# A change to a kernel

A Trainium2 kernel in raw Bass. Each change is traced through the code before it is run; then its result is given, and at the end why.

## The inputs

From the reference program:

~~~python
kernel_name = 'mk_xattn_seq_d2_seqx_r4_b05c26'
~~~

The reference program's inputs, by name, type and shape:

~~~text
x: float32 [16, 512, 256]
ctx_1024: float32 [16, 1601, 256]
mask_BxSxS2_ik1: int32 [16, 512, 1601]
mask_1xS2_bf0: bool [1, 1601]
L0_xattn_Wq: float32 [256, 256]
L0_xattn_bq: float32 [256]
L0_xattn_Wk: float32 [256, 256]
L0_xattn_bk: float32 [256]
L0_xattn_Wv: float32 [256, 256]
L0_xattn_bv: float32 [256]
L0_xattn_Wo: float32 [256, 256]
L0_xattn_bo: float32 [256]
L0_xattn_ln_g: float32 [256]
L0_xattn_ln_b: float32 [256]
L1_xattn_m_norm_w: float32 [256]
L1_xattn_in_proj_w: float32 [256, 1288]
L1_xattn_conv_w: float32 [768, 4]
L1_xattn_conv_b: float32 [768]
L1_xattn_dt_bias: float32 [8]
L1_xattn_A_log: float32 [8]
L1_xattn_D_skip: float32 [8]
L1_xattn_gnorm_w: float32 [512]
L1_xattn_out_proj_w: float32 [512, 256]
L1_xattn_ca_ln_w: float32 [256]
L1_xattn_ca_ln_b: float32 [256]
L1_xattn_Wq: float32 [256, 256]
L1_xattn_Wk: float32 [256, 256]
L1_xattn_Wv: float32 [256, 256]
L1_xattn_Wo: float32 [256, 256]
~~~

## The kernel

This version passes the check below. Parts that the changes do not touch are left out, as marked.

~~~python
from contextlib import ExitStack
import concourse.bass as bass
from concourse import mybir
F32 = mybir.dt.float32
BF16 = mybir.dt.bfloat16
F32R = mybir.dt.float32r
I32 = mybir.dt.int32
U8 = mybir.dt.uint8
ALU = mybir.AluOpType
ACT = mybir.ActivationFunctionType
AX = mybir.AxisListType
P = 128
H0, HD0 = 16, 16
H1, HD1 = 8, 32
GH = 4
G0, G1 = H0 // GH, H1 // GH
# ... lines 17 to 19 left out
TAPS = 4
MASKED = -(2.0 ** 100)
PADDED = -(2.0 ** 120)
EPS = 1e-5
NPART = 3
# ... lines 25 to 33 left out
def xattn_mamba(nc, x, xt, ctxt, mask, maskt, mask1, wq0, bq0, wk0, bk0, wv0, bv0, wo0, bo0, ln_g, ln_b,
                norm_w, w_in, conv_w, conv_b, dt_bias, a_log, d_skip, gnorm_w, w_out, ca_w, ca_b,
                wq1, wk1, wv1, wo1, out):
    B, T, D = x.shape
    S = ctxt.shape[2]
    QT = T // P
    DT = D // P
# ... lines 41 to 46 left out
    CHUNKS = [(c, min(CW, SE - c)) for c in range(0, SE, CW)]
    KCH = [(c, min(CW, S - c)) for c in range(0, S, CW)]
    NC = len(CHUNKS)
# ... lines 50 to 52 left out
    RAW = GH * QT * NC
    NENT = G0 * (RAW + 1) + NC + 1
    NCOUNT = G0 * (RAW + 1)
# ... lines 56 to 62 stand in the diff
    DCONST = 16
    LEAD = 1
# ... lines 65 to 67 left out
    NROWS = GH + 1 + 3 + 2 * G1 + G0 - 1
    SPN = 7 + len(ATANH) + 2
    CORDER = [XT, XT + 1] + list(range(XT))
    with ExitStack() as ctx:
        def sb(name, shape, dt):
            return ctx.enter_context(nc.sbuf_tensor(name, shape, dt))
        def sem(name):
            return ctx.enter_context(nc.semaphore(name))
# ... lines 76 to 94 left out
        keep1_c = cols[:, 64:65]
        small = sb("small", [P, 4], F32)
        ident = sb("ident", [P, P], F32)
        identb = sb("identb", [P, P], BF16)
        upto = sb("upto", [P, P], F32)
        after = sb("after", [P, P], F32)
        ones = sb("ones", [P, P], F32)
        pick0 = sb("pick0", [P, 32], F32)
        pick1 = sb("pick1", [P, 32], F32)
        sel = sb("sel", [P, QT, P], F32)
        rsm = sb("rsm", [P, P], F32)
        neghalf = sb("neghalf", [P, 4], F32)
        ctxs = sb("ctxs", [P, DT, S], F32)
        xres = sb("xres", [P, QT, D], F32)
# ... lines 109 to 120 left out
        stats = sb("stats", [P, QT, 6], F32)
        moments = sb("moments", [P, QT, 2], F32)
        rstd = sb("rstd", [P, 3, QT], F32)
# ... lines 124 to 143 left out
        wq1_s = at("wq1_s", [P, DT, D], F32)
# ... lines 145 to 161 left out
        QS1 = [by_head(qst[:, 2 * g:2 * g + 2, :].rearrange("p a n -> p (a n)")) for g in range(G1)]
        base = place[0]
        PR = at("PR", [P, 2, GH, T], F32)
        q1hl = at_offset("q1hl", [P, DT, NPART1, T], F32R, base + GH * T * 4)
# ... lines 166 to 178 left out
        xs1 = zs[:, 0:2, :].rearrange("p a (b d) -> p (a b) d", d=D)
        xn = at("xn", [P, DT, T], F32)
# ... lines 181 to 207 left out
        ps = ctx.enter_context(nc.psum_tensor("ps", [P, 8, 512], F32))
# ... lines 209 to 218 left out
        s_proj = sem("s_proj")
# ... lines 220 to 226 left out
        s_slot = sem("s_slot")
        s_k1pad = sem("s_k1pad")
# ... lines 229 to 235 stand in the diff
        s_nm1 = sem("s_nm1")
        s_mrow1 = sem("s_mrow1")
        s_mload1 = [sem(f"s_mload1_{g}") for g in range(G1)]
        s_stack = [sem(f"s_stack{i}") for i in range(G0)]
        s_mload = [sem(f"s_mload{i}") for i in range(G0)]
# ... lines 241 to 305 left out
        s_h = sem("s_h")
        s_g = sem("s_g")
        s_g2 = sem("s_g2")
        s_op = sem("s_op")
        s_gr1 = sem("s_gr1")
        s_gr = sem("s_gr")
        s_blk = sem("s_blk")
        s_st1 = sem("s_st1")
        s_mom1 = sem("s_mom1")
        s_rstd1 = sem("s_rstd1")
        s_xs1 = sem("s_xs1")
        s_xst1 = sem("s_xst1")
        s_xn1 = sem("s_xn1")
        s_fin = sem("s_fin")
        s_out = sem("s_out")
        def alone(eng):
            eng.nop(nofuse=True)
        V_LN = (KT - 4) * 3 // 4 + 1
        V_IN = KT - 4 - V_LN
        PJ = []
        for layer in range(2):
            q = [(layer, "q", i) for i in range(DT)]
            k = [[(layer, "k", (i, c)) for c in range(NC)] for i in range(DT)]
            v = [(layer, "v", i) for i in range(KT)]
            if layer == 0:
                FRONT, BACK, V0 = q + k[0], k[1], v
# ... lines 332 to 338 stand in the diff
        NREST, NREST0 = len(rest_index), len(FRONT + BACK)
# ... lines 340 to 344 left out
        pj_bank = {}
        for n, item in enumerate(FRONT):
            pj_bank[item] = 6 + n % 2
        for item in V0:
# ... lines 349 to 356 stand in the diff
                ENTRIES.append(("raw", gi, k))
# ... lines 358 to 366 left out
        for kind, _, _ in ENTRIES:
# ... lines 368 to 389 left out
        ENTRIES1 = [("raw", 0, k) for k in range(UNITS)]
        ENTRIES1 += [("raw", 1, k) for k in range(4)] + [("turn", 0, 0)]
        ENTRIES1 += [("raw", 1, k) for k in range(4, UNITS)]
# ... lines 393 to 408 stand in the diff
            return 4 if gi == G0 - 1 and half == 1 and t % 2 == 1 else 2 * half
        PIECES = [(0, i, c, n) for i in range(QT) for c, n in KCH]
        PIECES += [(1, i, 0, T) for i in range(KT - 1)] + [(1, KT - 1, 0, T // 2), (1, KT - 1, T // 2, T // 2)]
# ... lines 412 to 414 left out
        def piece_dram(b, piece):
            kind, i, c, n = piece
            if kind == 0:
                return mask[b, i * P:(i + 1) * P, c:c + n], P, n
# ... lines 419 to 424 stand in the diff
            nload = 0
            for dst, src in (
# ... lines 427 to 432 left out
                (bv_s[:, :], bv0.unsqueeze(0).broadcast_to([P, D])),
                (bo_s[:, :], bo0.unsqueeze(0).broadcast_to([P, D])),
                (lng_s[:, :], ln_g.unsqueeze(0).broadcast_to([P, D])),
# ... lines 436 to 459 left out
            def load_pieces(b, bnext, lo, hi, first):
                for n in range(lo, hi):
                    src, rows, w = piece_dram(bnext, PIECES[n])
                    if not first or n >= 2:
                        sp.wait_ge(s_conv, n - 1 if first else (b + 1) * NPIECE + n - 1)
# ... lines 465 to 470 left out
            def stack(b, gi):
# ... lines 472 to 474 left out
                if gi == 0:
                    sp.dma_start(KS[0][KROWS:SROWS, :, :], krows.rearrange("r (h s) -> r h s", h=GH))\
                        .then_inc(s_stack[0], 16)
                for n, (kpart, qpart) in enumerate(TERMS):
                    sp.dma_start(KS[gi][HD0 * n:HD0 * (n + 1), :, 0:S], khl[p0:p0 + 64, kpart, 0:S])\
                        .then_inc(s_stack[gi], 16)
                for n, (kpart, qpart) in enumerate(TERMS):
                    sp.dma_start(QS[gi][HD0 * n:HD0 * (n + 1), :, :], qhl[p0:p0 + 64, blk, qpart, :])\
                        .then_inc(s_stack[gi], 16)
            def maxima_row(b, gi):
                sp.wait_ge(s_mrow, b * G0 + gi + 1)
                alone(sp)
                sp.dma_start(QS[gi][KROWS:SROWS, :, :], mrow[gi % 2][:, :]).then_inc(s_mload[gi], 16)
            def stack_k1(b, g, half):
                sp.wait_ge(s_restfree, rests(b, K1[NC * g + NC // 2 * (half + 1) - 1]) + 1)
                alone(sp)
                lo, hi = KHALF[half]
                for n, (kpart, qpart) in enumerate(TERMS1):
                    sp.dma_start(f(KS1[g][HD1 * n:HD1 * (n + 1), :, lo:hi]), f(khl1[:, kpart, lo:hi]))\
                        .then_inc(s_k1[g][half], 16)
            def rows_q1(b):
                sp.wait_ge(s_yp, LEAD + (b + 1) * QT)
# ... lines 497 to 509 stand in the diff
            sp.wait_ge(s_dconst, DCONST)
# ... lines 511 to 513 left out
            sp.dma_start(qrows1[0:NPART, :], vbuf[0:NPART, 0:GH * T]).then_inc(s_rows, 16)
            for h in range(2):
                sp.dma_start(qrows1[NPART:NPART + 1, h * GH * T // 2:(h + 1) * GH * T // 2], m1src[1:2, 0:GH * T // 2])\
                    .then_inc(s_rows, 16)
            sp.wait_ge(s_rows, 16 * (GH + 1 + 3))
            for g in range(G1):
# ... lines 520 to 522 left out
            sp.wait_ge(s_rows, 16 * (GH + 1 + 3 + 2 * G1))
# ... lines 524 to 533 left out
            with sp.Fori(0, B) as b:
                bn = (b + 1) % B
                sp.wait_ge(s_out, LEAD + b * 16 * QT)
                alone(sp)
                sp.dma_start(xres[:, :, :], x[b].rearrange("(i p) d -> p i d", p=P)).then_inc(s_x, 16)
# ... lines 539 to 548 left out
                for g in range(G1):
# ... lines 550 to 553 left out
                alone(sp)
                load_xt(bn)
                sp.wait_ge(s_vfree, (b + 1) * KT)
# ... lines 557 to 564 stand in the diff
                stack(b + 1, 0)
                load_pieces(b, bn, QT * NC, NPIECE, False)
                sp.wait_ge(s_pv, LEAD + b * NG * KT + G0 * KT + KT)
                alone(sp)
# ... lines 569 to 571 left out
                alone(sp)
                stack(b + 1, 2)
                for i in range(QT):
                    sp.wait_ge(s_fin, LEAD + b * QT + i + 1)
                    alone(sp)
                    sp.dma_start(out[b, i * P:(i + 1) * P, :], xres[:, i, :]).then_inc(s_out, 16)
            sp.wait_ge(s_out, LEAD + B * QT * 16)
            sp.wait_ge(s_ctx, (B + 1) * 16)
            sp.wait_ge(s_xt, (B + 1) * 16)
            sp.wait_ge(s_mload[0], LEAD + (B + 1) * 16)
            for gi in range(3):
                sp.wait_ge(s_stack[gi], LEAD + (B + 1) * STACK[gi])
        @block.gpsimd
        def _(pool):
            nc.gpsimd.memset(wo0_s[:, :, :], 0.0).then_inc(s_const, 1)
            nc.gpsimd.memset(ident[:, :], 0.0).then_inc(s_const, 1)
            nc.gpsimd.memset(ones[:, :], 1.0).then_inc(s_const, 1)
            nc.gpsimd.memset(pick0[:, :], 0.0).then_inc(s_const, 1)
            nc.gpsimd.memset(pick1[:, :], 0.0).then_inc(s_const, 1)
            nc.gpsimd.memset(sel[:, :, :], 0.0).then_inc(s_const, 1)
            nc.gpsimd.memset(neghalf[:, :], -0.5).then_inc(s_const, 1)
# ... lines 593 to 608 left out
            def convert(n, count):
                kind, i, c, w = PIECES[n]
# ... lines 611 to 661 left out
            with pool.Fori(0, B) as b:
# ... lines 663 to 667 left out
                for i in range(QT):
                    nc.gpsimd.tensor_tensor(xres[:, i, :], xres[:, i, :], bo_s[:, :], ALU.add).then_inc(s_xb, 1)
# ... lines 670 to 678 left out
                nc.gpsimd.tensor_scalar(rstd[:, 0, :], moments[:, :, 1], EPS, 1.0, ALU.add, ALU.mult).then_inc(s_ve, 1)
                pool.wait_ge(s_ve, b + 1)
                nc.gpsimd.tensor_tensor(rstd[:, 0, :], rstd[:, 0, :], neghalf[:, :], ALU.pow).then_inc(s_rstd, 1)
# ... lines 682 to 709 left out
                def scale_u(c):
                    n = b * QT + c + 1
                    pool.wait_ge(s_g2, n)
                    alone(pool)
                    nc.gpsimd.tensor_scalar(rstd[:, 2, c:c + 1], ssq[:, c:c + 1], 0.25 / DI, EPS, ALU.mult, ALU.add)\
                        .then_inc(s_gr1, 1)
                    pool.wait_ge(s_gr1, n)
                    nc.gpsimd.tensor_tensor(rstd[:, 2, c:c + 1], rstd[:, 2, c:c + 1], neghalf[:, c:c + 1], ALU.pow)\
                        .then_inc(s_gr, 1)
                for c in range(QT - 1):
# ... lines 720 to 728 left out
                    if c > 0:
                        pool.wait_ge(s_zi, b * (QT - 1) + c)
                        nc.gpsimd.tensor_tensor(
                            Hst[:, :].rearrange("p (h e) -> p h e", h=HM),
                            Hst[:, :].rearrange("p (h e) -> p h e", h=HM),
# ... lines 734 to 750 stand in the diff
                pool.wait_ge(s_vfix, 1 + 2 * (b + 1))
                def piece(n):
# ... lines 753 to 759 stand in the diff
                    piece(n)
                n = PIECE2
# ... lines 762 to 778 left out
        def _(pe):
# ... lines 780 to 782 left out
            def project(b, item, bank, before):
                layer, kind, i = item
# ... lines 785 to 808 left out
                mm.then_inc(s_proj, 1)
            def left(b, e):
# ... lines 811 to 816 left out
                elif ENTRIES[e][0] == "turn1":
                    pe.wait_ge(s_mrow1, b * G1)
                else:
                    pe.wait_ge(s_rawfree, LEAD + b * NCOUNT + counted[e] + 1)
            def entry(b, e):
                kind, gi, k = ENTRIES[e]
                bank = 4 + e % 2
                if kind == "raw" and k == 0:
                    pe.wait_ge(s_stack[gi], LEAD + (b + 1) * STACK[gi])
# ... lines 826 to 830 left out
                if kind == "turn1":
                    pe.wait_ge(s_nm1, b * G1)
                    pe.transpose(ps[0:NPART1 * 16, bank, 0:P], f(nm1[:, :]), ident[:, :]).then_inc(s_t1, 1)
# ... lines 834 to 839 left out
                h, i, c = k // (QT * NC), k // NC % QT, k % NC
                c0, w = CHUNKS[c]
                pe.matmul(ps[:, bank, 0:w], QS[gi][0:KROWS, h, i * P:(i + 1) * P], KS[gi][0:KROWS, h, c0:c0 + w],
                          start=True, stop=True).then_inc(s_raw, 1)
            def entry1(b, n):
                kind, g, k = ENTRIES1[n]
                bank = 2 * (n % NSETS)
                if kind == "raw" and k == 0:
# ... lines 848 to 854 stand in the diff
                    pe.wait_ge(s_nm1, b * G1 + g + 1)
# ... lines 856 to 862 stand in the diff
            def scores(b, gi, t, between):
# ... lines 864 to 889 left out
            def times_v(b, gi, t, between):
                if t == 0:
# ... lines 892 to 895 left out
                    if gi > G0:
                        pe.wait_ge(s_scopy, b * G1 + gi - G0)
# ... lines 898 to 918 left out
            def sums(b, gi):
# ... lines 920 to 925 left out
                else:
                    pe.wait_ge(s_scopy, b * G1 + gi - G0 + 1)
# ... lines 928 to 944 left out
            def group(b, gi):
# ... lines 946 to 952 left out
                if gi < G0:
                    pe.wait_ge(s_mload[gi], LEAD + (b + 1) * 16)
                    pe.wait_ge(s_stack[gi], LEAD + (b + 1) * STACK[gi])
                    pe.wait_ge(s_slot, b * G0 + gi + 1)
                else:
                    pe.wait_ge(s_mload1[gi - G0], LEAD + (b + 1) * 16 * NPART1)
# ... lines 959 to 991 left out
            for first in (s_pv, s_yp):
                pe.nop(nofuse=True).then_inc(first, LEAD)
            pe.wait_ge(s_xt, 16)
            pe.wait_ge(s_ctx, 16)
            for n, item in enumerate(FRONT):
                project(0, item, pj_bank[item], FRONT[n - 2] if n >= 2 else None)
            for e in ALONE0:
                entry(0, e)
            with pe.Fori(0, B) as b:
# ... lines 1001 to 1004 left out
                project_out(wo0_s, 0, G0 - 1, G0, range(1, 2))
# ... lines 1006 to 1017 stand in the diff
                        item = second.pop(0)
                        project(b, item, pj_bank[item], SECOND[k - 2] if k >= 2 else None)
# ... lines 1020 to 1032 left out
                pe.wait_ge(s_xn, DT * (b + 1))
                for j in range(1 + NCH + XT):
                    bank = (2 + j) % 4
# ... lines 1036 to 1068 left out
                for c in range(QT - 1):
                    cs = slice(c * P, (c + 1) * P)
                    mm = pe.transpose(ps[:, 7, cs], xc[:, NCH - 2, cs], ident[:, :])
                mm.then_inc(s_bt, 1)
                def x_tokens(c):
# ... lines 1074 to 1076 left out
                    else:
                        pe.wait_ge(s_dx, b * QT + c)
# ... lines 1079 to 1085 stand in the diff
                    else:
                        pe.wait_ge(s_ut, b * QT + c)
# ... lines 1088 to 1093 stand in the diff
                    elif c == 1:
                        pe.wait_ge(s_btok, b + 1)
                    elif c == 2:
                        pe.wait_ge(s_GM, b + 1)
                    for k in range(XT):
                        mm = pe.matmul(ps[:, OUT_BANK[c], 0:D], yt[:, k, c * P:(c + 1) * P], wout_s[:, k, :],
                                       start=(k == 0), stop=(k == XT - 1))
                    mm.then_inc(s_op, 1)
                x_tokens(0)
                for c in range(QT):
                    cs = slice(c * P, (c + 1) * P)
                    nb = b * QT + c
                    if c > 0:
                        pe.wait_ge(s_h, LEAD + b * (QT - 1) + c)
# ... lines 1108 to 1127 left out
                    if c < QT - 1:
# ... lines 1129 to 1133 left out
                        else:
                            pe.wait_ge(s_h, LEAD + b * (QT - 1) + c)
# ... lines 1136 to 1158 stand in the diff
                    item = front.pop(0)
                    if n == 0:
                        pe.wait_ge(s_xt, 16 * (b + 2))
# ... lines 1162 to 1174 stand in the diff
                pe.wait_ge(s_norm, LEAD + b * NG + NG - 1)
                pe.wait_ge(s_p, (b + 1) * NG * KT * 2)
# ... lines 1177 to 1179 left out
                project_out(wo1_s, 0, G1 - 1, G1, range(1), 4)
                spread(b, NG - 1)
                pe.wait_ge(s_ctxn, LEAD + b * NG + NG)
                project_out(wo1_s, 0, G1 - 1, G1, range(1, QT - 1), 4)
# ... lines 1184 to 1187 left out
        def _(act):
# ... lines 1189 to 1191 left out
            def take(b, item, bank):
                layer, kind, i = item
                n = rests(b, item)
                if kind == "q":
                    for slot in (2 * i, 2 * i + 1):
                        act.wait_ge(s_stack[slot], LEAD + b * STACK[slot])
                    dst, src, r, bias = qhl[:, i, 0, :], ps[:, bank, 0:T], rest[:, 0:T], bq_c[:, i:i + 1]
                else:
                    c, w = KCH[i[1]]
                    src, r = ps[:, bank, 0:w], rest[:, 0:w]
                    if layer == 0:
                        for slot in range(2):
                            if i[0] == 0:
                                act.wait_ge(s_stack[2 + slot], LEAD + b * STACK[2 + slot])
                            else:
                                act.wait_ge(s_stack[slot], LEAD + (b + 1) * STACK[slot])
                        if i[0] == 0:
                            for g in range(G1):
                                for half in range(2):
                                    act.wait_ge(s_k1[g][half], LEAD + b * STACK1)
                        dst, bias = khl[:, 0, c:c + w], bk_c[:, i[0]:i[0] + 1]
                    else:
                        if i[0] == 0:
                            for slot in range(2, G0):
                                act.wait_ge(s_stack[slot], LEAD + (b + 1) * STACK[slot])
                        else:
                            act.wait_ge(s_k1[0][i[1] // (NC // 2)], LEAD + (b + 1) * STACK1)
                        dst, bias = khl1[:, 0, c:c + w], 0.0
                act.wait_ge(s_proj, b * NPJ + pj_index[item] + 1)
                nc.scalar.activation(dst, src, ACT.Identity, bias=bias)
                if not isinstance(n, int) or n > 0:
                    act.wait_ge(s_restfree, n)
                nc.scalar.activation(r, src, ACT.Identity, bias=bias).then_inc(s_rest, 1)
            def take_second(b, item):
                layer, kind, i = item
                if kind == "k":
                    take(b, item, pj_bank[item])
                    return
# ... lines 1230 to 1239 stand in the diff
                                     ps[:, 4:6, :].rearrange("p a n -> p (a n)"), ACT.Exp).then_inc(s_Ld, 1)
            def maxima_row1(b, g):
                act.wait_ge(s_mrow1, b * G1 + g + 1)
                alone(act)
                for e in range(NPART1):
                    nc.scalar.dma_start(f(QS1[g][MROW1 + 1 + e:MROW1 + 2 + e, :, :]), f(mrow1[16 * e:16 * e + 16, :]))\
                        .then_inc(s_mload1[g], 16)
            def exponentials(b, gi):
                scale = (HD0 if gi < G0 else HD1) ** -0.5
                for t in range(KT):
# ... lines 1250 to 1253 left out
                    for half in range(2):
# ... lines 1255 to 1257 left out
                        bank = head_bank(gi, t, half)
                        nc.scalar.activation(PR[:, t % 2, 2 * half:2 * half + 2, :], ps[:, bank:bank + 2, :],
                                             ACT.Exp, scale=scale).then_inc(s_p, 1)
# ... lines 1261 to 1264 left out
                if gi >= G0:
                    act.wait_ge(s_norm, LEAD + b * NG + gi)
                    nc.scalar.activation(rs[:, :], ps[:, 7, :], ACT.Copy).then_inc(s_scopy, 1)
                nc.scalar.activation(ctxn[:, g, :], ps[:, 6, :], ACT.Copy).then_inc(s_ctxn, 1)
# ... lines 1269 to 1273 left out
            with act.Fori(0, B) as b:
# ... lines 1275 to 1282 left out
                for k in range(DT):
                    nc.scalar.activation(xn[:, k, :], ps[:, k, :], ACT.Copy, scale=nw_c[:, k:k + 1]).then_inc(s_xn, 1)
# ... lines 1285 to 1287 left out
                def copy_raw(n):
                    ch, bank = CORDER[n], (3 + n) % 4
# ... lines 1290 to 1294 left out
                    nc.scalar.activation(xc[:, ch, :], ps[:, bank, :], ACT.Identity, bias=cb_c[:, ch:ch + 1],
                                         scale=cw_c[:, ch * TAPS + TAPS - 1:(ch + 1) * TAPS])
# ... lines 1297 to 1335 left out
                nc.scalar.activation(btok[:, :, :].rearrange("p c n -> p (c n)"), ps[:, 7, 0:(QT - 1) * P], ACT.Copy)\
                    .then_inc(s_btok, 1)
                for c in range(QT):
                    act.wait_ge(s_g, b * QT + c + 1)
                    nc.scalar.activation(th[:, c % 2, :], ug[:, c % 2, :], ACT.Square, accum_out=ssq[:, c:c + 1])\
                        .then_inc(s_g2, 1)
# ... lines 1342 to 1355 stand in the diff
                for g in range(G1):
                    exponentials(b, G0 + g)
        @block.vector
        def _(dve):
# ... lines 1360 to 1378 left out
            const(nc.vector.tensor_scalar(keep1_c, small[:, 0:1], -1.0, 1.0, ALU.mult, ALU.add))
            dve.wait_ge(s_dconst, nconst[0])
            const(nc.vector.tensor_scalar(m1src[0:1, 0:S], mask1_s[0:1, :], keep1_c[0:1, :], MASKED, ALU.mult, ALU.mult))
# ... lines 1382 to 1384 left out
            def take_v0(b, i):
                dve.wait_ge(s_proj, b * NPJ + pj_index[V0[i]] + 1)
                rows = P if i < KT - 1 else LAST
                nc.vector.tensor_tensor(
# ... lines 1389 to 1399 stand in the diff
                dve.wait_ge(s_rawfree, LEAD + b * NCOUNT + counted[e] + 1)
                nc.vector.tensor_reduce(mxr[:, :], mx[:, :, :].rearrange("p c n -> p n c"), AX.X, ALU.max)\
                    .then_inc(s_mx, 1)
                part = [nm0[:, 16 * e:16 * e + 16] for e in range(NPART)]
# ... lines 1404 to 1406 left out
                nc.vector.tensor_scalar(part[0], mxr[:, :], -1.0, None, ALU.mult).then_inc(s_mx, 1)
                dve.wait_ge(s_mx, n * NMX + 2)
                nc.vector.scalar_tensor_tensor(out=mrest[:, :], in0=mxr[:, :], scalar=-1.0, in1=part[0], op0=ALU.mult,
                                               op1=ALU.subtract).then_inc(s_mx, 1)
                dve.wait_ge(s_mx, n * NMX + 3)
                nc.vector.tensor_copy(part[1], mrest[:, :]).then_inc(s_mx, 1)
                dve.wait_ge(s_mx, n * NMX + 4)
                nc.vector.tensor_tensor(part[2], mrest[:, :], part[1], ALU.subtract).then_inc(s_nm, 1)
            def entry(b, e):
                kind, gi, k = ENTRIES[e]
# ... lines 1417 to 1419 left out
                if kind == "turn1":
                    dve.wait_ge(s_t1, b)
                    dve.wait_ge(s_mload1[0], LEAD + b * 16 * NPART1)
# ... lines 1423 to 1425 left out
                if kind == "turn":
                    before = gi - 2 if gi >= 2 else gi + 2
                    dve.wait_ge(s_mload[before], LEAD + (b + (1 if gi >= 2 else 0)) * 16)
# ... lines 1429 to 1440 left out
            def maxima1(b, g, n):
                m = b * G1 + g
                dve.wait_ge(s_r1free, LEAD + b * NENT1 + n + 1)
# ... lines 1444 to 1448 left out
                nc.vector.scalar_tensor_tensor(out=nm1[:, 16:32], in0=mxr[:, :], scalar=-1.0, in1=f(nm1[:, 0:16]),
                                               op0=ALU.mult, op1=ALU.subtract).then_inc(s_nm1, 1)
            def entry1(b, n):
                kind, g, k = ENTRIES1[n]
                bank = 2 * (n % NSETS)
                dve.wait_ge(s_r1, b * NENT1 + n + 1)
                if kind == "turn":
                    dve.wait_ge(s_mload1[1], LEAD + b * 16 * NPART1)
                    nc.vector.tensor_copy(mrow1[:, :], ps[0:NPART1 * 16, bank, 0:P]).then_inc(s_mrow1, 1)
                    dve.wait_ge(s_mrow1, b * G1 + g + 1)
                    nc.vector.memset(small[:, 1:2], 0.0).then_inc(s_r1free, 1)
                    return
                h, i, c, _ = raw1_place(k)
# ... lines 1462 to 1484 left out
            def group(b, gi):
                pos = gi - G0 if gi >= G0 else gi + G1
                be = b + 1 if gi >= G0 else b
                for t in range(KT + 1):
                    if gi == G0 - 1 and t < KT:
                        bank = head_bank(gi, t, 1)
# ... lines 1491 to 1511 left out
            with dve.Fori(0, B) as b:
# ... lines 1513 to 1532 left out
                for i in range(QT):
# ... lines 1534 to 1537 left out
                    nc.vector.tensor_tensor_reduce(xs[:, i, :], xres[:, i, :], xres[:, i, :], 1.0, 0.0, ALU.mult,
                                                   ALU.add, stats[:, i, 0:1]).then_inc(s_sq, 1)
# ... lines 1540 to 1597 left out
                for n in range(XT):
                    dve.wait_ge(s_zth, b * XT + n + 1)
                    nc.vector.scalar_tensor_tensor(out=zs[:, n, :], in0=th[:, n % 2, :], scalar=1.0,
                                                   in1=ps[:, (3 + NCH + n) % 4, :], op0=ALU.add, op1=ALU.mult)\
                        .then_inc(s_zs, 1)
                dve.wait_ge(s_xc, NCH * (b + 1))
                dve.wait_ge(s_zs, XT * (b + 1))
                def masked_windows(c):
# ... lines 1606 to 1611 stand in the diff
                dve.wait_ge(s_GM, b + 1)
                masked_windows(0)
                for c in range(QT):
# ... lines 1615 to 1626 left out
                    if c > 0:
# ... lines 1628 to 1631 left out
                            dve.wait_ge(s_g2, nb - 1)
                        nc.vector.tensor_tensor(u.rearrange("p (h e) -> p h e", h=HM),
# ... lines 1634 to 1639 stand in the diff
                        dve.wait_ge(s_tj, b * (QT - 1) + c)
                        nc.vector.tensor_tensor(u, u, zs[:, c, :], ALU.mult).then_inc(s_g, 1)
# ... lines 1642 to 1644 left out
                    if c < QT - 1:
                        dve.wait_ge(s_hp, b * (QT - 1) + c + 1)
                        if c == 0:
                            nc.vector.tensor_copy(Hst[:, :], ps[:, 4, :]).then_inc(s_h, 1)
# ... lines 1649 to 1676 stand in the diff
                for g in range(G1):
                    group(b, G0 + g)
                inverse(b, NG - 1)
                normalize(b, NG - 1)
                for i in range(QT):
                    dve.wait_ge(s_o, b * 2 * QT + QT + i + 1)
                    nc.vector.tensor_tensor(xres[:, i, :], ps[:, 4 + i, 0:D], xres[:, i, :], ALU.add).then_inc(s_fin, 1)
# ... lines 1684 to 1718 left out
~~~

## The check

Each version is built for the chip and then run in the instruction-level simulator with its race detector on. The run must end, and the outputs must be finite and agree with the reference within bounds. A version can fail by a data race, a semaphore race, a deadlock, NaN or inf, wrong values, a read of memory that it has not written, or a refusal by the build. The simulator fills memory that was never written with NaN and refuses most reads of bytes that still belong to an earlier tile.

## Change 1, to the kernel above

~~~diff
--- before.py
+++ after.py
@@ -56,7 +56,7 @@
     UNITS = GH * QT * NC // 2
     NENT1 = G1 * UNITS + 1
     NPJ0 = DT + NC + NC + KT
-    NPJ = 2 * NPJ0
+    NPJ = 2 * NPJ0 - DT
     NPIECE = QT * NC + KT + 1
     NCH = 2 * DI // P // 2 + 2
     XT = DI // P
@@ -229,7 +229,8 @@
         s_q1hi = sem("s_q1hi")
         s_q1 = sem("s_q1")
         s_k1 = [[sem(f"s_k1_{g}_{e}") for e in range(2)] for g in range(G1)]
-        s_qs1 = [sem(f"s_qs1_{g}") for g in range(G1)]
+        s_qs1 = [[sem(f"s_qs1_{g}_{p}") for p in range(2)] for g in range(G1)]
+        s_qp1 = sem("s_qp1")
         s_r1 = sem("s_r1")
         s_r1free = sem("s_r1free")
         s_mx1 = sem("s_mx1")
@@ -332,7 +333,7 @@
                 PJ += FRONT + BACK + V0
             else:
                 SECOND, LASTQ = v[:V_LN] + k[0] + v[V_LN:KT - 3] + k[1] + v[KT - 3:], q
-                PJ += SECOND + LASTQ
+                PJ += SECOND
         pj_index = {item: n for n, item in enumerate(PJ)}
         K1 = [item for item in SECOND if item[1] == "k"]
         rest_index = {item: n for n, item in enumerate(K1 + FRONT + BACK)}
@@ -349,8 +350,6 @@
             pj_bank[item] = 7
         for n, item in enumerate(SECOND):
             pj_bank[item] = 6 + n % 2
-        for n, item in enumerate(LASTQ):
-            pj_bank[item] = n % 2
         ENTRIES = []
         for gi in range(G0):
             for k in range(RAW):
@@ -393,16 +392,22 @@
         NSETS = 3
         assert len(ENTRIES1) == NENT1
         def raw1_place(k):
-            h, i, c = k // (QT * NC // 2), k // (NC // 2) % QT, k % (NC // 2)
+            part, k = k // (UNITS // NHALF), k % (UNITS // NHALF)
+            h, i, c = k // (HT * NC // 2), part * HT + k // (NC // 2) % HT, k % (NC // 2)
             return h, i, c, (PAIRED[2 * c], PAIRED[2 * c + 1])
         OUT_BANK = [5, 7, 6, 3]
-        XT1_BANK = [2, 4]
+        XT1_BANK = [4, 2]
+        Q1_BANK = [5, 1]
+        NHALF = 2
+        IDLE = 6
+        HW = T // NHALF
+        HT = QT // NHALF
         FILL0 = V_LN + 1
         FILL_AT = [1] * (NCH + XT) + [3]
         assert FILL0 + sum(FILL_AT) == KT + 2 * NC
         STACK = [2 * len(TERMS) * 16 + (16 if gi == 0 else 0) for gi in range(G0)]
         STACK1 = len(TERMS1) * 16
-        STACKQ1 = STACK1 + 16
+        STACKQ1 = [STACK1 + 16, STACK1]
         KHALF = [(0, KCH[NC // 2][0]), (KCH[NC // 2][0], S)]
         NMX = 4
         def head_bank(gi, t, half):
@@ -419,6 +424,7 @@
             rows = P if i < KT - 1 else LAST
             return maskt[b, i * P:i * P + rows, c:c + n], rows, n
         FRONT_EVERY = 7
+        TWICE = 20
         block = ctx.enter_context(nc.Block())
         @block.sync
         def _(sp):
@@ -497,13 +503,15 @@
                 alone(sp)
                 for g in range(G1):
                     sp.dma_start(f(QS1[g][KROWS1:MROW1 + 1, :, :]), qrows1.rearrange("r (h t) -> r h t", h=GH))\
-                        .then_inc(s_qs1[g], 16)
-            def stack_q1(b, g):
-                sp.wait_ge(s_q1, b * DT + g + 1)
+                        .then_inc(s_qs1[g][0], 16)
+            def stack_q1(b, part, g):
+                sp.wait_ge(s_q1, (b * NHALF + part) * DT + g + 1)
                 alone(sp)
+                cols1 = slice(part * HW, (part + 1) * HW)
                 for n, (kpart, qpart) in enumerate(TERMS1):
-                    sp.dma_start(f(QS1[g][HD1 * n:HD1 * (n + 1), :, :]), f(q1hl[:, g, qpart, :])).then_inc(s_qs1[g], 16)
-            for first in (*s_stack, *s_mload, *s_k1[0], *s_k1[1], *s_qs1, *s_mload1, s_out):
+                    sp.dma_start(f(QS1[g][HD1 * n:HD1 * (n + 1), :, cols1]), f(q1hl[:, g, qpart, cols1]))\
+                        .then_inc(s_qs1[g][part], 16)
+            for first in (*s_stack, *s_mload, *s_k1[0], *s_k1[1], *s_qs1[0], *s_qs1[1], *s_mload1, s_out):
                 sp.nop(nofuse=True).then_inc(first, LEAD)
             load_ctx(0)
             load_xt(0)
@@ -557,8 +565,9 @@
                 alone(sp)
                 load_ctx(bn)
                 rows_q1(b)
-                for g in range(G1):
-                    stack_q1(b, g)
+                for part in range(NHALF):
+                    for g in range(G1):
+                        stack_q1(b, part, g)
                 load_pieces(b, bn, PIECE1, QT * NC, False)
                 sp.wait_ge(s_restfree, rests(b + 1, FRONT[-1]) + 1)
                 alone(sp)
@@ -734,17 +743,21 @@
                             dec[:, 1, c * HM:(c + 1) * HM].unsqueeze(2).broadcast_to([P, HM, PD]), ALU.mult)\
                             .then_inc(s_hs, 1)
                         scale_u(c - 1)
-                scale_u(QT - 2)
-                scale_u(QT - 1)
-                for part in range(2):
-                    n, cols3 = 2 * b + part + 1, (slice(0, QT - 1), slice(QT - 1, QT))[part]
-                    pool.wait_ge(s_mom1, QT * b + QT - 1 + part)
+                def deviation1(i):
+                    n = QT * b + i + 1
+                    pool.wait_ge(s_mom1, n)
                     alone(pool)
-                    nc.gpsimd.tensor_scalar(rstd[:, 0, cols3], moments[:, cols3, 1], EPS, 1.0, ALU.add, ALU.mult)\
+                    nc.gpsimd.tensor_scalar(rstd[:, 0, i:i + 1], moments[:, i:i + 1, 1], EPS, 1.0, ALU.add, ALU.mult)\
                         .then_inc(s_ve1, 1)
                     pool.wait_ge(s_ve1, n)
-                    nc.gpsimd.tensor_tensor(rstd[:, 0, cols3], rstd[:, 0, cols3], neghalf[:, cols3], ALU.pow)\
+                    nc.gpsimd.tensor_tensor(rstd[:, 0, i:i + 1], rstd[:, 0, i:i + 1], neghalf[:, i:i + 1], ALU.pow)\
                         .then_inc(s_rstd1, 1)
+                deviation1(0)
+                scale_u(QT - 2)
+                deviation1(1)
+                scale_u(QT - 1)
+                deviation1(2)
+                deviation1(3)
                 pool.wait_ge(s_g2, QT * (b + 1))
                 alone(pool)
                 pad_masks()
@@ -753,7 +766,7 @@
                     convert(n, (b + 1) * 16 * HALF + 16 * (n // 2 + 1))
                 for n in range(PIECE1):
                     piece(n)
-                pool.wait_ge(s_q1hi, (b + 1) * DT)
+                pool.wait_ge(s_q1hi, (b + 1) * DT * NHALF)
                 alone(pool)
                 zero_pads(0)
                 for n in range(PIECE1, PIECE2):
@@ -848,7 +861,9 @@
                     for half in range(2):
                         pe.wait_ge(s_k1[g][half], LEAD + (b + 1) * STACK1)
                     pe.wait_ge(s_k1pad, G1 * (b + 2))
-                    pe.wait_ge(s_qs1[g], LEAD + (b + 1) * STACKQ1)
+                    pe.wait_ge(s_qs1[g][0], LEAD + (b + 1) * STACKQ1[0])
+                if kind == "raw" and k == UNITS // NHALF:
+                    pe.wait_ge(s_qs1[g][1], LEAD + (b + 1) * STACKQ1[1])
                 if n >= NSETS:
                     pe.wait_ge(s_r1free, LEAD + b * NENT1 + n - NSETS + 1)
                 if kind == "turn":
@@ -856,7 +871,7 @@
                     pe.transpose(ps[0:NPART1 * 16, bank, 0:P], f(nm1[:, :]), ident[:, :]).then_inc(s_r1, 1)
                     return
                 h, i, _, cc = raw1_place(k)
-                for e in range(2):
+                for e in (0, 1) * (2 if n >= NENT1 - TWICE else 1):
                     mm = pe.matmul(ps[:, bank + e, 0:CW], QS1[g][0:MROW1 + 1, h, i * P:(i + 1) * P],
                                    KS1[g][0:MROW1 + 1, h, cc[e]:cc[e] + CW], start=True, stop=True)
                 mm.then_inc(s_r1, 1)
@@ -1006,12 +1021,6 @@
                 sums(b, G0 - 1)
                 pe.wait_ge(s_wl, 16 * NRELOAD * (b + 1))
                 second = list(SECOND)
-                def project_q1(item, lo, hi):
-                    i = item[2]
-                    for k in range(DT):
-                        mm = pe.matmul(ps[:, pj_bank[item], lo:hi], wq1_s[:, k, i * P:(i + 1) * P], xn[:, k, lo:hi],
-                                       start=(k == 0), stop=(k == DT - 1))
-                    return mm
                 def fill(n):
                     for _ in range(n):
                         k = len(SECOND) - len(second)
@@ -1079,7 +1088,7 @@
                     for i in range(XT):
                         mm = pe.transpose(ps[:, 1, i * P:(i + 1) * P], xc[:, i, c * P:(c + 1) * P], ident[:, :])
                     mm.then_inc(s_tok, 1)
-                def project_block(c):
+                def project_block(c, beside_copy=None):
                     pe.wait_ge(s_g, b * QT + c + 1)
                     if c == 0:
                         pe.wait_ge(s_zs, XT * (b + 1))
@@ -1088,6 +1097,8 @@
                     for i in range(XT):
                         mm = pe.transpose(ps[:, 0, i * P:(i + 1) * P], ug[:, c % 2, i * P:(i + 1) * P], ident[:, :])
                     mm.then_inc(s_gt, 1)
+                    if beside_copy is not None:
+                        beside_copy()
                     pe.wait_ge(s_ut, b * QT + c + 1)
                     if c == 0:
                         pe.wait_ge(s_Ld, QT * (b + 1))
@@ -1136,23 +1147,33 @@
                         pe.matmul(ps[:, 4, :], btok[:, c, :], dx2[:, :], start=True, stop=True).then_inc(s_hp, 1)
                     if c > 0:
                         project_block(c - 1)
+                def idle(n, bank):
+                    for _ in range(n):
+                        pe.matmul(ps[:, bank, 0:2 * P], ones[:, :], sel[:, 0:2, :], start=True, stop=True)
+                def transposes1(part):
+                    for i in range(part * HT, (part + 1) * HT):
+                        pe.wait_ge(s_xs1, b * QT + i + 1)
+                        for k in range(DT):
+                            col = k * HW + (i - part * HT) * P
+                            mm = pe.transpose(ps[:, XT1_BANK[part], col:col + P], xs1[:, i, k * P:(k + 1) * P], ident[:, :])
+                    mm.then_inc(s_xst1, 1)
+                def queries1(part):
+                    pe.wait_ge(s_xn1, (NHALF * b + part + 1) * DT)
+                    for n, item in enumerate(LASTQ):
+                        for k in range(DT):
+                            mm = pe.matmul(ps[:, Q1_BANK[part], n * HW:(n + 1) * HW], wq1_s[:, k, n * P:(n + 1) * P],
+                                           xn[:, k, part * HW:(part + 1) * HW], start=(k == 0), stop=(k == DT - 1))
+                        mm.then_inc(s_qp1, 1)
                 pe.wait_ge(s_ti, (b + 1) * (QT - 1))
-                project_block(QT - 1)
+                pe.wait_ge(s_h, LEAD + (b + 1) * (QT - 1))
+                project_block(QT - 1, lambda: transposes1(0))
+                queries1(0)
                 pe.wait_ge(s_tj, (b + 1) * (QT - 1))
-                pe.wait_ge(s_h, LEAD + (b + 1) * (QT - 1))
-                for i in range(QT):
-                    pe.wait_ge(s_xs1, b * QT + i + 1)
-                    for k in range(DT):
-                        mm = pe.transpose(ps[:, XT1_BANK[k], i * P:(i + 1) * P], xs1[:, i, k * P:(k + 1) * P], ident[:, :])
-                    if i >= QT - 2:
-                        mm.then_inc(s_xst1, 1)
-                    if i == QT - 2:
-                        pe.wait_ge(s_xn1, 2 * DT * b + DT)
-                        for item in LASTQ:
-                            project_q1(item, 0, i * P + P)
-                pe.wait_ge(s_xn1, 2 * DT * (b + 1))
-                for item in LASTQ:
-                    project_q1(item, (QT - 1) * P, T).then_inc(s_proj, 1)
+                idle(2, 1)
+                transposes1(1)
+                idle(2, 1)
+                queries1(1)
+                idle(IDLE, 6)
                 front = list(FRONT)
                 def forward():
                     n = len(FRONT) - len(front)
@@ -1162,13 +1183,14 @@
                         pe.wait_ge(s_ctx, 16 * (b + 2))
                         pe.wait_ge(s_vfree, (b + 1) * KT)
                     project(b + 1, item, pj_bank[item], FRONT[n - 2] if n >= 2 else None)
-                pe.wait_ge(s_q1, (b + 1) * DT)
+                pe.wait_ge(s_q1, (b + 1) * DT * NHALF)
                 for n in range(NENT1):
                     entry1(b, n)
                     if n % FRONT_EVERY == FRONT_EVERY - 1 and front:
                         forward()
                 assert not front
                 pe.wait_ge(s_rest, rests(b + 1, FRONT[-1]) + 1)
+                idle(4, 7)
                 pe.wait_ge(s_r1free, LEAD + (b + 1) * NENT1)
                 for g in range(G1):
                     group(b, G0 + g)
@@ -1230,10 +1252,11 @@
                 act.wait_ge(s_proj, b * NPJ + pj_index[item] + 1)
                 rows = P if i < KT - 1 else LAST
                 nc.scalar.activation(v1[0:rows, i, :], ps[0:rows, pj_bank[item], 0:D], ACT.Copy).then_inc(s_vfree, 1)
-            def take_q1(b, item):
-                act.wait_ge(s_proj, b * NPJ + pj_index[item] + 1)
-                nc.scalar.activation(q1hl[:, item[2], 0, :], ps[:, pj_bank[item], 0:T], ACT.Copy, scale=keep1_c)\
-                    .then_inc(s_q1hi, 1)
+            def take_q1(b, part, item):
+                i, cols1 = item[2], slice(part * HW, (part + 1) * HW)
+                act.wait_ge(s_qp1, (b * NHALF + part) * DT + i + 1)
+                nc.scalar.activation(q1hl[:, i, 0, cols1], ps[:, Q1_BANK[part], i * HW:(i + 1) * HW], ACT.Copy,
+                                     scale=keep1_c).then_inc(s_q1hi, 1)
             def window_decays(b, c):
                 act.wait_ge(s_D, b * QT + c + 1)
                 nc.scalar.activation(window(c).rearrange("p h t -> p (h t)"),
@@ -1342,14 +1365,14 @@
                     act.wait_ge(s_gt, b * QT + c + 1)
                     nc.scalar.activation(yt[:, :, c * P:(c + 1) * P], ps[:, 0, :].rearrange("p (a n) -> p a n", a=XT),
                                          ACT.Copy).then_inc(s_ut, 1)
-                for part in range(2):
-                    cols3 = (slice(0, (QT - 1) * P), slice((QT - 1) * P, T))[part]
-                    act.wait_ge(s_xst1, 2 * b + part + 1)
+                for part in range(NHALF):
+                    act.wait_ge(s_xst1, NHALF * b + part + 1)
                     for k in range(DT):
-                        nc.scalar.activation(xn[:, k, cols3], ps[:, XT1_BANK[k], cols3], ACT.Identity,
+                        nc.scalar.activation(xn[:, k, part * HW:(part + 1) * HW],
+                                             ps[:, XT1_BANK[part], k * HW:(k + 1) * HW], ACT.Identity,
                                              bias=cab_c[:, k:k + 1], scale=caw_c[:, k:k + 1]).then_inc(s_xn1, 1)
-                for item in LASTQ:
-                    take_q1(b, item)
+                    for item in LASTQ:
+                        take_q1(b, part, item)
                 for n, item in enumerate(FRONT):
                     take(b + 1, item, pj_bank[item])
                 maxima_row1(b, 0)
@@ -1389,11 +1412,12 @@
                     v0[0:rows, i, 0:H0 * VW].rearrange("p (h c) -> p h c", c=VW)[:, :, 0:HD0],
                     ps[0:rows, 7, 0:D].rearrange("p (h c) -> p h c", c=HD0),
                     bv_s[0:rows, :].rearrange("p (h c) -> p h c", c=HD0), ALU.add).then_inc(s_projfree, 1)
-            def low_q1(b, item):
-                i = item[2]
-                dve.wait_ge(s_q1hi, b * DT + i + 1)
-                nc.vector.scalar_tensor_tensor(out=q1hl[:, i, 1, :], in0=ps[:, pj_bank[item], 0:T], scalar=keep1_c,
-                                               in1=f(q1hl[:, i, 0, :]), op0=ALU.mult, op1=ALU.subtract)\
+            def low_q1(b, part, item):
+                i, cols1 = item[2], slice(part * HW, (part + 1) * HW)
+                dve.wait_ge(s_q1hi, (b * NHALF + part) * DT + i + 1)
+                nc.vector.scalar_tensor_tensor(out=q1hl[:, i, 1, cols1], in0=ps[:, Q1_BANK[part], i * HW:(i + 1) * HW],
+                                               scalar=keep1_c, in1=f(q1hl[:, i, 0, cols1]), op0=ALU.mult,
+                                               op1=ALU.subtract)\
                     .then_inc(s_q1, 1)
             def maxima(b, gi, e):
                 n = b * G0 + gi
@@ -1606,6 +1630,22 @@
                     dve.wait_ge(s_Ld, b * QT + c + 1)
                     nc.vector.tensor_tensor(window(c), window(c), GM[:, c, :].unsqueeze(1).broadcast_to([P, HM, P]),
                                             ALU.mult).then_inc(s_M, 1)
+                def block_out(i):
+                    n = b * QT + i + 1
+                    dve.wait_ge(s_op, n)
+                    dve.wait_ge(s_gr, n)
+                    nc.vector.scalar_tensor_tensor(out=xres[:, i, :], in0=ps[:, OUT_BANK[i], 0:D], scalar=rstd[:, 2, i:i + 1],
+                                                   in1=xres[:, i, :], op0=ALU.mult, op1=ALU.add).then_inc(s_blk, 1)
+                    dve.wait_ge(s_blk, n)
+                    nc.vector.bn_stats(stats[:, i, :], xres[:, i, :]).then_inc(s_st1, 1)
+                    dve.wait_ge(s_st1, n)
+                    alone(dve)
+                    nc.vector.bn_aggr(moments[:, i, :], stats[:, i, :]).then_inc(s_mom1, 1)
+                def rows_out(i):
+                    dve.wait_ge(s_rstd1, b * QT + i + 1)
+                    dve.wait_ge(s_mom1, b * QT + i + 1)
+                    nc.vector.tensor_scalar(xs1[:, i, :], xres[:, i, :], moments[:, i, 0:1], rstd[:, 0, i:i + 1],
+                                            ALU.subtract, ALU.mult).then_inc(s_xs1, 1)
                 dve.wait_ge(s_G, b + 1)
                 nc.vector.tensor_tensor(GM[:, :, :], ps[:, 6, :].rearrange("p (c t) -> p c t", c=QT),
                                         upto[:, :].unsqueeze(1).broadcast_to([P, QT, P]), ALU.mult).then_inc(s_GM, 1)
@@ -1634,6 +1674,8 @@
                                                 ps[:, 3, :].rearrange("p (h e) -> p h e", h=HM),
                                                 dec[:, 2, c * HM:(c + 1) * HM].unsqueeze(2).broadcast_to([P, HM, PD]),
                                                 ALU.mult).then_inc(s_ti, 1)
+                        if c > 1:
+                            block_out(c - 2)
                         dve.wait_ge(s_yp, LEAD + nb + 1)
                         dve.wait_ge(s_ti, b * (QT - 1) + c)
                         nc.vector.tensor_tensor(u, ps[:, 2, :], u, ALU.add).then_inc(s_tj, 1)
@@ -1649,28 +1691,17 @@
                         else:
                             dve.wait_ge(s_hs, b * (QT - 2) + c)
                             nc.vector.tensor_tensor(Hst[:, :], ps[:, 4, :], Hst[:, :], ALU.add).then_inc(s_h, 1)
-                def block_out(i):
-                    n = b * QT + i + 1
-                    dve.wait_ge(s_op, n)
-                    dve.wait_ge(s_gr, n)
-                    nc.vector.scalar_tensor_tensor(out=xres[:, i, :], in0=ps[:, OUT_BANK[i], 0:D], scalar=rstd[:, 2, i:i + 1],
-                                                   in1=xres[:, i, :], op0=ALU.mult, op1=ALU.add).then_inc(s_blk, 1)
-                    dve.wait_ge(s_blk, n)
-                    nc.vector.bn_stats(stats[:, i, :], xres[:, i, :]).then_inc(s_st1, 1)
-                    dve.wait_ge(s_st1, n)
-                    alone(dve)
-                    nc.vector.bn_aggr(moments[:, i, :], stats[:, i, :]).then_inc(s_mom1, 1)
-                def rows_out(i):
-                    dve.wait_ge(s_rstd1, 2 * b + i // (QT - 1) + 1)
-                    dve.wait_ge(s_mom1, b * QT + i + 1)
-                    nc.vector.tensor_scalar(xs1[:, i, :], xres[:, i, :], moments[:, i, 0:1], rstd[:, 0, i:i + 1],
-                                            ALU.subtract, ALU.mult).then_inc(s_xs1, 1)
-                for i in range(QT):
-                    block_out(i)
-                for i in range(QT):
-                    rows_out(i)
+                            if c == 2:
+                                rows_out(0)
+                rows_out(1)
+                block_out(2)
+                block_out(3)
+                rows_out(2)
                 for item in LASTQ:
-                    low_q1(b, item)
+                    low_q1(b, 0, item)
+                rows_out(3)
+                for item in LASTQ:
+                    low_q1(b, 1, item)
                 for n in range(NENT1):
                     entry1(b, n)
                 dve.wait_ge(s_conv, (b + 1) * NPIECE + QT * NC)
~~~

### Trace

1. The hunks in order.
- `NPJ = 2 * NPJ0 - DT`; `s_qs1` becomes [g][part]; `s_qp1` is new.
- `PJ += SECOND` drops `LASTQ`, and its `pj_bank` loop goes.
- `raw1_place` splits the units into halves. `XT1_BANK` = [4, 2], `Q1_BANK` = [5, 1], and `STACKQ1` is a pair.
- `stack_q1` runs per half of T; `rows_q1` now posts to `s_qs1[g][0]`.
- GpSimd: `deviation1(i)` per row block, interleaved with `scale_u`.
- GpSimd: the `s_q1hi` target doubles.
- TensorE: split `s_qs1` waits, doubled matmuls in late entries, `project_q1` removed, `beside_copy`, `idle`, `transposes1`, `queries1`.
- ScalarE: `take_q1` per part.
- VectorE: `block_out(0)`, `block_out(1)` and `rows_out(0)` move into the c loop; `low_q1` runs per part.

2. Counts of `s_proj`. Layer 0 has DT+2NC+KT items and `SECOND` has KT+2NC, so their sum is 2*NPJ0 - DT. The query matmuls now increment `s_qp1` only: values 4b+1, 4b+2 for part 0 and 4b+3, 4b+4 for part 1. `take_q1` waits `(b * NHALF + part) * DT + i + 1`, the same values with DT = 2 (D = 256, since the output groups and `G1 = 2` fit). `s_q1hi` and `s_q1` rise four per trip; the waits use `(b + 1) * DT * NHALF`. Counts match.

3. Units. With T = 512, HT = 2 and UNITS = 2·GH·NC. For k = 0: h 0, i 0, c 0. At k = UNITS/2, part is 1, so h 0, i 2. At k = UNITS-1: h = GH-1, i = 3, c = NC/2-1. Every (h, i, c) appears once. Does TensorE read part 1 columns too early? i is 0 or 1 until k = UNITS/2, where `pe.wait_ge(s_qs1[g][1], ...)` stands. Each g has all its k in ascending order in `ENTRIES1`, so that line closes the question.

4. The query DMAs. `s_qs1[g][0]` collects 16 for the rows plus STACK1; part 1 collects STACK1; both get `LEAD`. Each wait is for the full total, as the Trainium skill's DMA page requires. The destination [32, 4, 256] and source [128, 256] hold the same elements in row·4+h order. `stack_k1` already has a strided column slice of this form. No shape or order fault appears.

5. VectorE inside the c loop: can `block_out(0)` at c = 2 block its own producer? It needs `s_op` 1, issued by `project_block(0)` in TensorE's trip c = 1 after `s_g` 1 and `s_ut` 1. It needs `s_gr` 1, from `scale_u(0)` in GpSimd's trip c = 1. Both need only VectorE trip 0 or 1 work in the printed lines. At c = 3, `block_out(1)` needs `s_op` 2 from TensorE's trip 2 and `s_gr` 2 from `scale_u(1)` at GpSimd c = 2; `s_g` 2 came from VectorE trip 1. No cycle.

6. `rows_out(0)` at c = 2 needs `s_rstd1` 1. GpSimd runs `deviation1(0)` straight after its loop, whose last wait on another engine is `s_g2` 2. `s_mom1` 1 was posted by `block_out(0)` earlier in the same VectorE trip. `rows_out(1)` needs `deviation1(1)`, behind `scale_u(2)` (`s_g2` 3); `s_g` 3 came in trip 2. `block_out(3)` needs `scale_u(3)`, which precedes `deviation1(2)`, so there is no circular wait there.

7. The tail. TensorE in `project_block(3, ...)` waits `s_g` 4, transposes to bank 0, then waits `s_xs1` 1 and 2. VectorE posts both before `block_out(3)`. TensorE then issues `s_op` 4 and `queries1(0)`. VectorE goes on: `block_out(2)`, `block_out(3)`, `rows_out(2)`, `low_q1` part 0 (ScalarE needs only `s_qp1`), `rows_out(3)`. TensorE's `transposes1(1)` waits for the last. No deadlock.

8. `xs1` overlays `zs[:, 0:2, :]`. Blocks 0 and 1 lie in `zs[:, 0]`, blocks 2 and 3 in `zs[:, 1]`. `rows_out(0)` at c = 2 overwrites a slice whose gate product was at c = 0, and the `s_op` 1 chain followed `s_g` 1. Blocks 2 and 3 come after trip 3. No live gate is destroyed.

9. Banks reused.
- Bank 4: `s_h` at (b+1)·3 is now waited before `transposes1(0)`.
- Bank 5: `block_out(0)` read it, and `s_xs1` 1 follows through `s_blk`, `s_st1` and `s_mom1`.
- Bank 2: `s_tj` precedes `transposes1(1)`.
- Bank 1: token reads precede the last `s_tj` on VectorE; the exact dx lines are left out.
- Bank 6: `idle(IDLE, 6)` follows `s_xs1` 3, hence `block_out(2)`.
- Bank 7: `idle(4, 7)` follows `s_rest` for `FRONT[-1]`.
- The first `entry1` follows all four `s_q1`, and those follow `block_out(3)` and both copies.

10. Two queries share a bank. Query 0 occupies columns 0..255 and query 1 columns 256..511. `start=True` for query 1 clears written bits across the bank but not data; query 0 has already ended, so its values stand. `mm.then_inc(s_qp1, 1)` releases ScalarE to read columns 0..255 while TensorE may write 256..511, and `low_q1` item 0 may overlap `take_q1` item 1. On silicon the skill's PSUM page calls such bank × quadrant overlap a `PSUM_COLLISION`. Does it fail here? The bytes are disjoint and every byte access is ordered. Whether the simulator's detector works at bank granularity is not shown. This stays open as the main risk.

11. Overlays. `xn` half 0 and `q1hl` half 0 are now written earlier, the latter before `xs1` blocks 2 and 3 are consumed. `q1hl` sits at `base + GH * T * 4`; what `yt`, `zs` and `xn` alias is in left-out lines, so no fault is claimed. `queries1(0)` follows the last output matmul in TensorE order, which covers `yt` against `q1hl`.

12. Added matmuls. `idle` reads initialised `ones` and `sel`; its output has 256 columns, the same count as `sel[:, 0:2, :]`. The doubled entries use `start=True`, so they rewrite equal values before `s_r1` is posted. `deviation1` handles [P, 1] operands in SBUF, legal on GpSimd, with `s_ve1` between the pair.

13. Counts, order and values close. The riskiest new access is ScalarE's read of `ps[:, Q1_BANK[part], ...]` beside the second query's matmul; `s_qp1` orders its bytes but not its bank. With no overlapping bytes and no printed sign of bank-level checking, the forecast leans to a pass, with a bank conflict as the chief alternative.

Verdict before the run: it passes the check (chance of passing: 62 in 100).

### Result

The version failed with a data race.

~~~text
PsumBankConflict: PSUM bank conflict (core 0): Activation READ(ps) and the earlier PE WRITE(ps) both use PSUM bank 5, partitions 0-31, and nothing orders them: the earlier instruction is PE instruction #1158 and engine Activation is only synchronized with PE instructions through #1156.
Prior Instruction I-3961 :  PE Matmult out=[dt.float32@ps_set+2816:[[4096, 128], [1, 256]]] in=[dt.float32@xn_68_set+512:[[1024, 128], [1, 256]], dt.float32@wq1_s_53_set+384:[[512, 128], [1, 128]]] start_tensor_calc=False stop_tensor_calc=True tile_size=(128, 128) tile_position=(0, 0)  update:S[s_qp1]++1
Current Instruction I-6423 : ACT Activation wait:S[s_qp1]>=R[Activation_tmp_6420] out=[dt.float32r@q1hl_59_set:[[2048, 128], [1, 256]]] in=[dt.float32@ps_set+2560:[[4096, 128], [1, 256]], 0, dt.float32@cols_set+64:[[96, 128], [1, 1]], 0] func=ActivationFunctionType.Copy  update:S[s_q1hi]++1
~~~

## Trying a fix

Step 10 found it: write #1158 is query 1's final matmul into bank 5, and Activation's take of query 0 is ordered only through #1156. The repair here orders whole banks: `take_q1` waits for DT queries and `low_q1` for DT copies; the latter closes the ScalarE-VectorE overlap.

~~~diff
--- before.py
+++ after.py
@@ -1255,5 +1255,5 @@
             def take_q1(b, part, item):
                 i, cols1 = item[2], slice(part * HW, (part + 1) * HW)
-                act.wait_ge(s_qp1, (b * NHALF + part) * DT + i + 1)
+                act.wait_ge(s_qp1, (b * NHALF + part + 1) * DT)
                 nc.scalar.activation(q1hl[:, i, 0, cols1], ps[:, Q1_BANK[part], i * HW:(i + 1) * HW], ACT.Copy,
                                      scale=keep1_c).then_inc(s_q1hi, 1)
@@ -1415,5 +1415,5 @@
             def low_q1(b, part, item):
                 i, cols1 = item[2], slice(part * HW, (part + 1) * HW)
-                dve.wait_ge(s_q1hi, (b * NHALF + part) * DT + i + 1)
+                dve.wait_ge(s_q1hi, (b * NHALF + part + 1) * DT)
                 nc.vector.scalar_tensor_tensor(out=q1hl[:, i, 1, cols1], in0=ps[:, Q1_BANK[part], i * HW:(i + 1) * HW],
                                                scalar=keep1_c, in1=f(q1hl[:, i, 0, cols1]), op0=ALU.mult,
~~~

Within each half, TensorE finishes both queries, then ScalarE copies both, then VectorE reads the bank. Neither wait closes a cycle: `queries1` needs no query copy, and ScalarE's copies need no `low_q1` of that half. Increment totals stay the same. Halves use banks 5 and 1, and the first `entry1` still follows all `s_q1`. The remaining risk is a second fault, such as an overlay of `q1hl` or `xn` in left-out lines, now written earlier. Chance of passing: 79 in 100.

The patched version passed the check.

The run confirms that the two widened waits suffice for the check; the patched version was not run on a chip. One sentence of the try is too broad: `queries1(1)` does come after the query copies of part 0, because ScalarE posts the `s_xn1` counts of part 1 after them. Those copies need only `queries1(0)`, so there is still no cycle. The patch cures the fault and keeps the split by halves. It gives up the overlap of query 0's copy with query 1's matmuls, and of `low_q1` with the next `take_q1`. Giving each query of a half its own bank, in `Q1_BANK` and the lines that index it, is another place to mend; each bank used would have to be free at that point. The `low_q1` hunk was not tested alone.

## Why change 1 failed

The rule that decides the case is the message's: accesses by two engines to one PSUM bank and the same partitions need an order, even over disjoint bytes. Before the change, `pj_bank[item] = n % 2` gave each query its own bank. On a chip, the Trainium skill's PSUM page measures a TensorE write overlapping a ScalarE read there as `PSUM_COLLISION` with wrong read data, disjoint columns included.

The trace in hindsight. Step 10 found the pair and left it open: "Whether the simulator's detector works at bank granularity is not shown." It had itself cited a bank × quadrant overlap as a `PSUM_COLLISION`, which is a rule by bank and not by address. So "The bytes are disjoint and every byte access is ordered" says nothing about the order over the bank.

Step 13 decided the open point wrongly by resting the pass on "no overlapping bytes".

Step 9 checked each bank only against its former users, not the two queries inside the new use. `transposes1` shows the contrast: it fills one bank too, but posts `s_xst1` once, after all its writes. The patched version reaches the same order from the reader's side. It also removes the second conflict named in step 10, since `low_q1` now waits until both copies of the half are done.

To carry over. When a change packs two matmul results into one PSUM bank and signals each separately, check that the reader of the first is ordered against other engines' writes and reads of the second by bank and quadrant; disjoint columns do not help.
